# A change to a kernel

A Trainium2 kernel in raw Bass. Each change is traced through the code before it is run; then its result is given, and at the end why.

## The inputs

From the reference program:

~~~python
kernel_name = 'mk_conv_preact_d4_conv_nchw512_r4_a10635'
~~~

The reference program's inputs, by name, type and shape:

~~~text
x: float32 [4, 128, 16, 16]
L0_conv_Wq: float32 [128, 128]
L0_conv_bq: float32 [128]
L0_conv_Wk: float32 [128, 128]
L0_conv_bk: float32 [128]
L0_conv_Wv: float32 [128, 128]
L0_conv_bv: float32 [128]
L0_conv_Wo: float32 [128, 128]
L0_conv_bo: float32 [128]
L1_conv_conv_w: float32 [128, 8, 3, 3]
L1_conv_bn1_gamma: float32 [128]
L1_conv_bn1_beta: float32 [128]
L1_conv_bn2_gamma: float32 [128]
L1_conv_bn2_beta: float32 [128]
L1_conv_prelu_a: float32 [128]
L2_conv_dw_w: float32 [128, 1, 3, 3]
L2_conv_dw_b: float32 [128]
L2_conv_bn1_g: float32 [128]
L2_conv_bn1_b: float32 [128]
L2_conv_bn1_m: float32 [128]
L2_conv_bn1_v: float32 [128]
L2_conv_pw_w: float32 [128, 128, 1, 1]
L2_conv_pw_b: float32 [128]
L2_conv_bn2_g: float32 [128]
L2_conv_bn2_b: float32 [128]
L2_conv_bn2_m: float32 [128]
L2_conv_bn2_v: float32 [128]
L3_conv_w_qkv: float32 [384, 128]
L3_conv_w_out: float32 [128, 128]
L3_conv_b_out: float32 [128]
~~~

## The kernel

This version passes the check below. Parts that the changes do not touch are left out, as marked.

~~~python
import concourse.bass as bass
from concourse import mybir
from contextlib import ExitStack
B, C, H, W = 4, 128, 16, 16
N = H * W
HALF = N // 2
TAPS = 9
PH, PW = H + 2, W + 2
GN_GROUP = C // 32
CONV_GROUP = C // 16
HEAD = 16
CONV_FAN = CONV_GROUP * TAPS
# ... lines 13 to 29 left out
def build(nc, x, early, late, out):
# ... lines 31 to 39 left out
    with ctx:
        def sb(name, shape, dt=fp32):
            return ctx.enter_context(nc.sbuf_tensor(name, shape, dt))
        def sem(name):
            return ctx.enter_context(nc.semaphore(name))
# ... lines 45 to 133 left out
        vt3 = sb("vt3", [C, B, 2, C])
        kt3 = sb("kt3", [C, B, 2, C])
        ctxT = sb("ctxT", [C, B, C])
        proj = sb("proj", [C, B, C])
        st = sb("gn_stats", [C, 4, B, 6])
        mv = sb("gn_mean_sq", [C, 4, B, 3])
        msq0 = sb("gn_mean_squared", [C, B])
        squares = sb("squares", [C, 2, B, N])
        gs = sb("gn_group", [C, 4, B, 2])
        ve = sb("gn_var_eps", [C, 4, B])
# ... lines 144 to 150 stand in the diff
        bn1_dev_sq = sb("bn1_deviation_sq", [C, B])
        bn1_sq = sb("bn1_mean_sq", [C, B])
        bn1_inv = sb("bn1_inv_var", [C, B])
        bn1_tmp = sb("bn1_products", [C, 2, B])
        bn1_e2 = sb("bn1_e2", [C, 2])
        bn_mv = sb("bn_mean_var", [C, 2, 2])
        bn_ve = sb("bn_var_eps", [C, 2])
        bn_rs = sb("bn_rstd", [C, 2])
        bn_scale = sb("bn_scale", [C, 2])
        bn_shift = sb("bn_shift", [C, 2])
        bn2_st = sb("bn2_stats", [C, B, 6])
        banks = [ctx.enter_context(nc.psum_tensor(f"bank{i}", [C, 512], fp32)) for i in range(8)]
        q_ps, k_ps = banks[0][:, 0:N], banks[1][:, 0:N]
        v_ps = banks[2][:, 0:N]
        s_ps = [banks[3], banks[4]]
        valid_ps = banks[3][:, 0:N]
        pt_ps = banks[5]
        o_ps = [banks[i][:, 0:N] for i in (6, 0, 6, 1)]
        setup_ps = banks[6]
        warm_ps = banks[4]
        conv_ps = [banks[i][:, 0:N] for i in (0, 1, 2, 5)]
        dw_ps = [[banks[i][:, 0:N] for i in pair] for pair in ((3, 4), (0, 1))]
        pw_ps = [banks[i][:, 0:N] for i in (6, 2, 3, 4)]
        linear_ps = [banks[3][:, 0:N], banks[4][:, 0:N]]
        late_warm_ps = banks[6]
        gap_warm_ps = banks[5]
        l2_row_ps = banks[4][:, N:N + C]
        k3_ps = [banks[(6, 2)[b % 2]][:, 0:N] for b in range(B)]
        vt_ps = banks[5][:, 0:N]
        kt_ps = banks[1][:, 0:N]
        pj_ps = banks[4][:, 0:C]
        y_ps = [banks[(6, 2)[b % 2]][:, 0:N] for b in range(B)]
        gn_ps = banks[7]
        cx_ps = [banks[(7, 3)[b % 2]][:, 0:C] for b in range(B)]
        x_in = [sem("x_in0"), sem("x_in1")]
        early_in = sem("early_in")
        late_in = sem("late_in")
        halves_in = sem("halves_in")
        stored = sem("stored")
        pool_step = sem("pool_step")
        dve_step = sem("dve_step")
        warm_ready = sem("warm_ready")
        gn_consts = sem("gn_consts")
        pool_consts = sem("pool_consts")
        sum_masks = sem("sum_masks")
        head_mask_ready = sem("head_mask_ready")
        conv_w_ready = sem("conv_w_ready")
# ... lines 198 to 209 left out
        var_ready = [sem(f"var_ready{i}") for i in range(4)]
        rstd_ready = [sem(f"rstd_ready{i}") for i in range(4)]
        t_ready = [sem(f"t_ready{i}") for i in range(4)]
        q_mm, k_mm, v_mm = sem("q_mm"), sem("k_mm"), sem("v_mm")
        q_ready, k_ready, v_ready = sem("q_ready"), sem("k_ready"), sem("v_ready")
        s_mm = sem("s_mm")
        nmax_ready = sem("nmax_ready")
        exp_ready = sem("exp_ready")
        pt_mm, pt_ready = sem("pt_mm"), sem("pt_ready")
        o_mm = sem("o_mm")
# ... lines 220 to 226 stand in the diff
        sign_ready = sem("sign_ready")
        conv_mm = sem("conv_mm")
        bn2_st_ready = sem("bn2_st_ready")
        h1_ready = sem("h1_ready")
        h1_neg_ready = sem("h1_neg_ready")
        bn2_mean_ready, bn2_scale_ready = sem("bn2_mean_ready"), sem("bn2_scale_ready")
        conv_neg_ready, minus_x1_res_ready = sem("conv_neg_ready"), sem("minus_x1_res_ready")
        bn2_diag_ready, linear_mm = sem("bn2_diag_ready"), sem("linear_mm")
        x1_h1_ready = sem("x1_h1_ready")
        x2_ready = sem("x2_ready")
# ... lines 237 to 289 left out
        def _(pool):
            steps = [0]
            def step(ins):
                steps[0] += 1
                ins.then_inc(pool_step, 1)
                pool.wait_ge(pool_step, steps[0])
# ... lines 296 to 322 left out
            for i, name in enumerate(("bv", "bo")):
                ins = nc.gpsimd.tensor_scalar(bias_rows[:, i, :], ones[:, :], ep[:, EC[name]], 0.0,
                                              ALU.mult, ALU.add)
# ... lines 326 to 329 left out
            def x_bias(b):
                pool.wait_ge(setup_done, 2)
                pool.wait_ge(x_in[min(b, 1)], 16)
                nc.gpsimd.tensor_tensor(xb[:, b, :].rearrange("p (a c) -> p a c", a=2),
                                        xs[0][:, b, :].rearrange("p (a c) -> p a c", a=2),
                                        v_bias.unsqueeze(1).to_broadcast([C, 2, C]),
                                        ALU.add).then_inc(xb_ready, 1)
# ... lines 337 to 339 left out
            def conv_weights(taps):
                pool.wait_ge(conv_sign_ready, 1)
                groups = C // CONV_GROUP
                for tap in taps:
                    ins = nc.gpsimd.tensor_tensor(
                        conv_w[:, tap, :].rearrange("p (g o) -> p g o", o=CONV_GROUP),
                        conv_sign[:, tap, :].unsqueeze(1).to_broadcast([C, groups, CONV_GROUP]),
                        conv_mask[:, :].unsqueeze(2).to_broadcast([C, groups, CONV_GROUP]), ALU.mult)
                ins.then_inc(conv_w_ready, 1)
            def x1_sums(b):
# ... lines 350 to 363 stand in the diff
            def l2_constants():
                pool.wait_ge(halves_in, 16 * 13)
                bias, gain, beta, mean, var = (l2p[:, :, i] for i in range(0, 10, 2))
                step(nc.gpsimd.tensor_scalar(l2_ve[:, :], var, 1.0, EPS, ALU.mult, ALU.add))
                step(root(l2_rs[:, :], l2_ve[:, :]))
                nc.gpsimd.tensor_tensor(l2_t[:, :], bias, mean, ALU.subtract)
                step(nc.gpsimd.tensor_tensor(l2_scale[:, :], l2_rs[:, :], gain, ALU.mult))
                step(nc.gpsimd.tensor_tensor(l2_t2[:, :], l2_t[:, :], l2_scale[:, :], ALU.mult))
                step(nc.gpsimd.tensor_tensor(l2_shift[:, :], l2_t2[:, :], beta, ALU.add))
                nc.gpsimd.tensor_scalar(limit1[:, 0:2], l2_shift[:, 0:2], -1.0, DW_THRESH,
                                        ALU.mult, ALU.add)
                nc.gpsimd.tensor_scalar(limit1[:, 2:4], l2_shift[:, 3:5], -1.0, DW_THRESH,
                                        ALU.mult, ALU.add)
                nc.gpsimd.tensor_scalar(limit2[:, :], l2_shift[:, 2:3], -1.0, PW_THRESH,
                                        ALU.mult, ALU.add).then_inc(l2_consts, 1)
            def valid_mask():
                step(nc.gpsimd.memset(valid[:, :, :], 0.0))
                nc.gpsimd.memset(valid[:, 1:H + 1, 1:W + 1], 1.0)
                nc.gpsimd.tensor_scalar(group_sum[:, :], group_avg[:, :], 1.0 / N, 0.0,
                                        ALU.mult, ALU.add).then_inc(sum_masks, 1)
            def group_swaps():
                there = group_swap[:, :].rearrange("p (h s o) -> p s h o", h=2, s=2)
                here = group_avg[:, :].rearrange("p (h s o) -> p s h o", h=2, s=2)
                for side in range(2):
                    ins = nc.gpsimd.tensor_scalar(there[:, side], here[:, 1 - side], 1.0 / N, 0.0,
                                                  ALU.mult, ALU.add)
# ... lines 390 to 396 left out
            def gn2_mean_diag(p):
                pool.wait_ge(group_read[2], p + 1)
                nc.gpsimd.tensor_tensor(
                    mean_diag[:, p, :, :], ident_tile[:, :].unsqueeze(1).to_broadcast([C, 2, TILE]),
                    gs2[:, p, 4:6].unsqueeze(2).to_broadcast([C, 2, TILE]),
                    ALU.mult).then_inc(mean_diag_ready, 1)
            def gn2_scale(p):
# ... lines 404 to 406 left out
                step(nc.gpsimd.tensor_tensor(ve2[:, p, :], gs2[:, p, 1:4:2], gs2_sq[:, p, :],
                                             ALU.subtract))
# ... lines 409 to 411 left out
            def x3_sum_less_floor(b):
                pool.wait_ge(x3_ready, b + 1)
                nc.gpsimd.tensor_scalar(mv[:, 3, b, 0:1], floor[:, b:b + 1], -float(N),
                                        x3_sum[:, b:b + 1], ALU.mult,
                                        ALU.add).then_inc(x3_sum_ready, 1)
            def mean_with_floor(b):
                pool.wait_ge(group_read[3], b + 1)
                nc.gpsimd.tensor_tensor(mean_floor[:, b:b + 1], gs[:, 3, b, 0:1], floor[:, b:b + 1],
                                        ALU.add).then_inc(mean_floor_ready, 1)
# ... lines 421 to 430 left out
            def out_bias_less_floor(b):
                pool.wait_ge(floor_ready, b + 1)
                nc.gpsimd.tensor_tensor(out_bias[:, b:b + 1], lp[:, LC["b_out"]], floor[:, b:b + 1],
                                        ALU.subtract).then_inc(out_bias_ready, 1)
# ... lines 435 to 443 left out
            conv_weights(range(0, 3))
            x_bias(1)
            conv_weights(range(3, 6))
            x1_sums(0)
            x_bias(2)
            conv_weights(range(6, TAPS))
            x_bias(3)
            x1_sums(1)
            gn_root(1, 0)
# ... lines 453 to 469 stand in the diff
            x3_sum_less_floor(1)
            mean_with_floor(0)
            gn_root(3, 0)
            mean_with_floor(1)
            gn_root(3, 1)
            norm_bias_out(1)
            out_bias_less_floor(2)
            x3_sum_less_floor(2)
            out_bias_less_floor(3)
# ... lines 479 to 488 left out
        def _(act):
# ... lines 490 to 508 left out
            def q_out(b):
                act.wait_ge(q_mm, b + 1)
                nc.scalar.activation(q[:, b, :], q_ps, ACT.Identity,
                                     bias=bq_s[:, :], scale=SCALE).then_inc(q_ready, 1)
# ... lines 513 to 518 left out
            def v_out(b):
                act.wait_ge(v_mm, b + 1)
                nc.scalar.activation(vt[:, b, :, :].rearrange("p a c -> p (a c)"), v_ps,
                                     ACT.Copy).then_inc(v_ready, 1)
            def x1_square(b):
                act.wait_ge(x1_ready, 2 * b + 2)
                nc.scalar.activation(squares[:, 0, b, :], xs[1][:, b, :], ACT.Square,
                                     accum_out=mv[:, 1, b, 2:3]).then_inc(x1_square_ready, 1)
# ... lines 527 to 557 left out
            def square_sum2(b):
                act.wait_ge(x2_ready, b + 1)
                nc.scalar.activation(squares[:, 0, b, :].rearrange("p (h w) -> p h w", h=H),
                                     x2_inside[:, b], ACT.Square,
                                     accum_out=mv[:, 2, b, 2:3]).then_inc(stats_ready[2], 1)
            def square_sum3(b):
                act.wait_ge(x3_ready, b + 1)
                nc.scalar.activation(squares[:, 1, b, :], xs[3][:, b, :], ACT.Square,
                                     bias=floor[:, b:b + 1], scale=-1.0,
                                     accum_out=mv[:, 3, b, 2:3]).then_inc(stats_ready[3], 1)
# ... lines 568 to 584 left out
            def softmax3(b):
                act.wait_ge(nmax3_ready, b + 1)
                nc.scalar.activation(e3[:, b, :], k3_ps[b], ACT.Exp, bias=nmax3[:, b:b + 1],
                                     accum_out=sum3[:, b:b + 1]).then_inc(e3_ready, 1)
            def q3_out(b):
                act.wait_ge(q3_mm, b + 1)
                nc.scalar.activation(q3[:, b, :], q_ps, ACT.Copy).then_inc(q3_done[b], 1)
            def v3_out(b):
                act.wait_ge(vt3_mm, b + 1)
                nc.scalar.activation(vt3[:, b, :, :].rearrange("p a c -> p (a c)"), vt_ps,
                                     ACT.Copy).then_inc(vt3_ready, 1)
            def kt3_out(b):
                act.wait_ge(kt3_mm, b + 1)
                nc.scalar.activation(kt3[:, b, :, :].rearrange("p a c -> p (a c)"), kt_ps,
                                     ACT.Copy).then_inc(kt3_ready, 1)
            def project_out(b):
                act.wait_ge(pj_mm, b + 1)
                act.wait_ge(rinv3_ready, b + 1)
                nc.scalar.activation(proj[:, b, :], pj_ps, ACT.Copy,
                                     scale=rinv3[:, b:b + 1]).then_inc(pj_ready, 1)
            act.wait_ge(setup_done, 1)
            dw_diagonal(0)
            dw_diagonal(1)
# ... lines 608 to 618 stand in the diff
            q_out(2)
            dw_diagonal(7)
            dw_diagonal(8)
            prob_out(0)
            q_out(3)
            softmax(1)
            softmax(2)
            prob_out(1)
            x1_square(0)
            softmax(3)
# ... lines 629 to 643 left out
            negative_part(1)
            negative_part(2)
            square_sum2(0)
            negative_part(3)
            square_sum2(1)
            square_sum2(2)
            square_sum2(3)
            relu1(0, 0)
            relu1(0, 1)
            square_sum3(0)
# ... lines 654 to 678 stand in the diff
        @block.vector
        def _(dve):
            steps = [0]
            made = {}
            def square(image):
                return image.rearrange("p (h w) -> p h w", h=H)
            def step(ins, *name):
                steps[0] += 1
                made[name] = steps[0]
                ins.then_inc(dve_step, 1)
            def settle(*name):
                dve.wait_ge(dve_step, made[name])
# ... lines 691 to 693 left out
            def tile_consts():
                dve.wait_ge(pool_consts, 1)
                nc.vector.tensor_reduce(ident_tile[:, :],
                                        ident[:, :].rearrange("p (g o) -> p o g", g=TILES),
                                        X_AXIS, ALU.add).then_inc(ident_tile_ready, 1)
            def gn_stats(layer, b):
                step(nc.vector.bn_stats(st[:, layer, b, :], xs[layer][:, b, :]), "stats", layer, b)
            def gn_aggr(layer, b):
                settle("stats", layer, b)
                step(nc.vector.bn_aggr(mv[:, layer, b, 0:2], st[:, layer, b, :]), "aggr", layer, b)
            def gn_mean_sq(layer, b):
                settle("aggr", layer, b)
                nc.vector.scalar_tensor_tensor(
                    out=mv[:, layer, b, 2:3], in0=mv[:, layer, b, 0:1], scalar=mv[:, layer, b, 0:1],
                    in1=mv[:, layer, b, 1:2], op0=ALU.mult, op1=ALU.add).then_inc(stats_ready[layer], 1)
            def group_out(layer, b):
                dve.wait_ge(group_ready[layer], b + 1)
                nc.vector.tensor_tensor(gs[:, layer, b, :], gn_ps[:, 0:2], eps_row[:, 0:2],
                                        ALU.add).then_inc(group_read[layer], 1)
            def group_var(layer, b):
                dve.wait_ge(group_read[layer], b + 1)
                g = gs[:, layer, b, :]
                nc.vector.scalar_tensor_tensor(
                    out=ve[:, layer, b:b + 1], in0=g[:, 0:1], scalar=g[:, 0:1], in1=g[:, 1:2],
                    op0=ALU.mult, op1=ALU.subtract, reverse1=True).then_inc(var_ready[layer], 1)
            def normalise(layer, b, dst, roots_done):
# ... lines 720 to 723 left out
                nc.vector.tensor_scalar(dst, xs[layer][:, b, :], mean, rstd[:, layer, b:b + 1],
                                        ALU.subtract, ALU.mult).then_inc(
# ... lines 726 to 734 left out
            group_out(0, 0)
            gn_stats(0, 2)
            group_var(0, 0)
# ... lines 738 to 741 left out
            settle("aggr", 0, B - 1)
            step(nc.vector.tensor_tensor(msq0[:, 1:B], mv[:, 0, 1:B, 0], mv[:, 0, 1:B, 0], ALU.mult),
                 "msq0")
            settle("msq0")
            nc.vector.tensor_tensor(mv[:, 0, 1:B, 2], mv[:, 0, 1:B, 1], msq0[:, 1:B],
                                    ALU.add).then_inc(stats_ready[0], 1)
            def other_group_vars():
                dve.wait_ge(group_ready[0], 2)
                nc.vector.tensor_tensor(
                    gs[:, 0, 1:B, :], gn_ps[:, 0:2 * (B - 1)].rearrange("p (b f) -> p b f", f=2),
                    eps_row[:, 0:2].unsqueeze(1).to_broadcast([C, B - 1, 2]),
                    ALU.add).then_inc(group_read[0], 1)
# ... lines 754 to 756 left out
                settle("gm_sq")
                nc.vector.tensor_tensor(ve[:, 0, 1:B], gs[:, 0, 1:B, 1], msq0[:, 1:B],
                                        ALU.subtract).then_inc(var_ready[0], 1)
            w_out = lp[:, LC["conv_out"]]
            def sw_stats():
                dve.wait_ge(late_in, 16)
                step(nc.vector.bn_stats(sw_st[:, :], w_out), "sw_st")
                step(nc.vector.tensor_scalar(one_minus_a[:, :], lp[:, LC["prelu"]], -1.0, 1.0,
                                             ALU.mult, ALU.add), "one_minus_a")
            def sw_aggr():
                settle("sw_st")
                step(nc.vector.bn_aggr(sw_mv[:, :], sw_st[:, :]), "sw_mv")
            def sw_variance():
                settle("sw_mv")
                nc.vector.tensor_scalar(sw_var[:, :], sw_mv[:, 1:2], CONV_FAN / (CONV_FAN - 1.0),
                                        None, ALU.mult).then_inc(sw_var_ready, 1)
                step(nc.vector.tensor_scalar(sw_dev[:, :], w_out, sw_mv[:, 0:1], None, ALU.subtract),
                     "sw_dev")
            def sw_abs_sum():
                settle("sw_dev")
                step(nc.vector.tensor_reduce(sw_abs[:, :], sw_dev[:, :], X_AXIS, ALU.add,
                                             apply_absolute_value=True), "sw_abs")
            def sw_scale():
                dve.wait_ge(sw_rstd_ready, 1)
                settle("sw_abs")
                step(nc.vector.tensor_scalar(sw[:, :], sw_abs[:, :], 1.0 / CONV_FAN, sw_rstd[:, :],
                                             ALU.mult, ALU.mult), "sw")
            def sw_products():
                settle("sw")
# ... lines 786 to 790 left out
            def k_out(b):
                dve.wait_ge(k_mm, b + 1)
                nc.vector.tensor_scalar(k[:, b, :], k_ps, ep[:, EC["bk"]], None,
                                        ALU.add).then_inc(k_ready, 1)
            def row_max(b):
                dve.wait_ge(s_mm, b + 1)
                nc.vector.tensor_reduce(nmax[:, b, :],
                                        s_ps[b % 2][:, :].rearrange("p (a c) -> p a c", a=2),
                                        X_AXIS, ALU.max, negate=True).then_inc(nmax_ready, 1)
# ... lines 800 to 802 left out
            def x1_out(b):
                dve.wait_ge(o_mm, b + 1)
                dve.wait_ge(xb_ready, b + 1)
                settle("rinv", b)
                for par in range(2):
                    side = slice(par * HALF, (par + 1) * HALF)
                    nc.vector.scalar_tensor_tensor(
                        out=xs[1][:, b, side], in0=o_ps[b][:, side], scalar=rinv[:, b, par:par + 1],
                        in1=xb[:, b, side], op0=ALU.mult, op1=ALU.add,
                        accum_out=x1_sum[:, b, par:par + 1]).then_inc(x1_ready, 1)
            def v_late_out(b):
                dve.wait_ge(v_mm, b + 1)
                nc.vector.tensor_copy(vt[:, b, :, :].rearrange("p a c -> p (a c)"),
# ... lines 816 to 824 stand in the diff
                step(nc.vector.reciprocal(bn1_inv[:, :], ve[:, 1, :]), "bn1_inv")
                settle("bn1_dev")
# ... lines 827 to 832 stand in the diff
                step(nc.vector.scalar_tensor_tensor(
                    out=bn1_tmp[:, 0, :], in0=bn1_sq[:, :], scalar=1.0 / B, in1=bn1_inv[:, :],
                    op0=ALU.mult, op1=ALU.mult, accum_out=bn1_e2[:, 0:1]), "bn1_e2")
            def bn1_mean():
                dve.wait_ge(rstd_ready[1], B)
                step(nc.vector.scalar_tensor_tensor(
                    out=bn1_tmp[:, 1, :], in0=bn1_dev[:, :], scalar=1.0 / B, in1=rstd[:, 1, :],
                    op0=ALU.mult, op1=ALU.mult, accum_out=bn_mv[:, 0, 0:1]), "bn_mv", 0)
                settle("bn1_e2")
                step(nc.vector.tensor_scalar(bn1_e2[:, 1:2], bn1_e2[:, 0:1], EPS, None, ALU.add),
                     "bn1_e2_eps")
            def bn1_var():
                settle("bn1_e2_eps")
                mean = bn_mv[:, 0, 0:1]
                nc.vector.scalar_tensor_tensor(
                    out=bn_ve[:, 0:1], in0=mean, scalar=mean, in1=bn1_e2[:, 1:2], op0=ALU.mult,
                    op1=ALU.subtract, reverse1=True).then_inc(bn_var_ready, 1)
            def bn_scale_out(i):
                dve.wait_ge(bn_rstd_ready, i + 1)
                if i == 1:
                    settle("sw_gamma")
# ... lines 854 to 859 left out
            def bn2_minus_shift():
                dve.wait_ge(bn2_scale_ready, 1)
                nc.vector.scalar_tensor_tensor(
                    out=bn_shift[:, 1:2], in0=bn_mv[:, 1, 0:1], scalar=bn_scale[:, 1:2],
                    in1=lp[:, LC["bn2_beta"]], op0=ALU.mult,
                    op1=ALU.subtract).then_inc(bn_shift_ready, 1)
            def bn_shift_out(i):
                settle("bn_scale", i)
                beta = lp[:, LC["bn1_beta"]]
                nc.vector.scalar_tensor_tensor(
                    out=bn_shift[:, i:i + 1], in0=bn_mv[:, i, 0:1], scalar=bn_scale[:, i:i + 1],
                    in1=beta, op0=ALU.mult, op1=ALU.subtract, reverse1=True).then_inc(bn_shift_ready, 1)
# ... lines 872 to 878 left out
            def bn2_var():
                dve.wait_ge(bn2_mean_ready, 1)
                settle("sw_sq")
                nc.vector.tensor_scalar(bn_ve[:, 1:2], bn_mv[:, 1, 1:2], sw_sq[:, :], EPS,
                                        ALU.mult, ALU.add).then_inc(bn_var_ready, 1)
            def linear_parts():
                dve.wait_ge(t_ready[1], 2)
                step(nc.vector.tensor_scalar(res_beta[:, :, :], res[:, 0:2, :], lp[:, LC["bn2_beta"]],
                                             None, ALU.add), "res_beta")
                settle("res_beta")
                nc.vector.scalar_tensor_tensor(
                    out=minus_x1_res[:, :, :], in0=xs[1][:, 0:2, :], scalar=-1.0,
                    in1=res_beta[:, :, :], op0=ALU.mult,
                    op1=ALU.subtract).then_inc(minus_x1_res_ready, 1)
            def h1_minus_out(b):
                dve.wait_ge(bn2_scale_ready, 1)
                dve.wait_ge(conv_neg_ready, b + 1)
                nc.vector.scalar_tensor_tensor(
                    out=h1[:, b, :], in0=conv_neg[:, b, :], scalar=bn_scale[:, 1:2],
                    in1=res_beta[:, b, :], op0=ALU.mult, op1=ALU.subtract).then_inc(h1_ready, 1)
            def h1_out(b):
                dve.wait_ge(bn2_scale_ready, 1)
                nc.vector.scalar_tensor_tensor(
                    out=h1[:, b, :], in0=conv_ps[b], scalar=bn_scale[:, 1:2], in1=res[:, b, :],
                    op0=ALU.mult, op1=ALU.add).then_inc(h1_ready, 1)
            def x1_h1_out(b):
                dve.wait_ge(bn_shift_ready, 2)
                dve.wait_ge(h1_ready, b + 1)
                nc.vector.scalar_tensor_tensor(
                    out=x1_h1[:, b, :], in0=h1[:, b, :], scalar=bn_shift[:, 1:2],
                    in1=xs[1][:, b, :], op0=ALU.subtract, op1=ALU.add).then_inc(x1_h1_ready, 1)
            def x2_first_out(b):
                dve.wait_ge(h1_neg_ready, b + 1)
                dve.wait_ge(linear_mm, b + 1)
                if b == 0:
                    settle("x2_border")
                nc.vector.scalar_tensor_tensor(
                    out=x2_inside[:, b], in0=square(h1_neg[:, b, :]), scalar=one_minus_a[:, :],
                    in1=square(linear_ps[b]), op0=ALU.mult, op1=ALU.subtract,
                    accum_out=mv[:, 2, b, 0:1]).then_inc(x2_ready, 1)
            def x2_out(b):
                dve.wait_ge(h1_neg_ready, b + 1)
                dve.wait_ge(x1_h1_ready, b - 1)
                nc.vector.scalar_tensor_tensor(
                    out=x2_inside[:, b], in0=square(h1_neg[:, b, :]), scalar=one_minus_a[:, :],
                    in1=square(x1_h1[:, b, :]), op0=ALU.mult, op1=ALU.add,
                    accum_out=mv[:, 2, b, 0:1]).then_inc(x2_ready, 1)
            def means2(p):
                dve.wait_ge(group_ready[2], p + 1)
                nc.vector.tensor_tensor(gs2[:, p, :], gn_ps[:, 0:6], eps_row[:, :],
                                        ALU.add).then_inc(group_read[2], 1)
# ... lines 930 to 943 left out
            def prune1_weights(p, r):
                dve.wait_ge(h2_max_ready, 2 * p + (1 if r == 1 else 2))
                if p == 0 and r == 1:
                    dve.wait_ge(pw_scaled_ready, 1)
                nc.vector.scalar_tensor_tensor(
                    out=pw_kept[:, p, r, :], in0=amax1[:, p, r:r + 1].to_broadcast([C, C]),
                    scalar=limit1[:, 2 * p + r:2 * p + r + 1], in1=pw_scaled[:, 2 * p + r, :], op0=ALU.is_ge,
                    op1=ALU.mult).then_inc(pwT_ready, 1)
# ... lines 952 to 955 left out
            def prune2_floor(b):
                settle("amax", b)
                nc.vector.scalar_tensor_tensor(
                    out=floor[:, b:b + 1], in0=amax[:, b:b + 1], scalar=limit2[:, :],
                    in1=l2_shift[:, 2:3], op0=ALU.is_lt,
                    op1=ALU.subtract).then_inc(floor_ready, 1)
            def x3_out(b):
                dve.wait_ge(floor_ready, b + 1)
                nc.vector.scalar_tensor_tensor(
                    out=square(xs[3][:, b, :]), in0=square(pw_ps[b]), scalar=floor[:, b:b + 1],
                    in1=x2_inside[:, b], op0=ALU.max, op1=ALU.add,
                    accum_out=x3_sum[:, b:b + 1]).then_inc(x3_ready, 1)
            def norm3(b):
                normalise(3, b, t3[:, b, :], b + 1)
            def q3_out(b):
                dve.wait_ge(q3_mm, b + 1)
                nc.vector.tensor_copy(q3[:, b, :], q_ps).then_inc(q3_done[b], 1)
            def k3_max(b):
                dve.wait_ge(k3_mm, b + 1)
                nc.vector.tensor_reduce(nmax3[:, b:b + 1], k3_ps[b], X_AXIS, ALU.max,
                                        negate=True).then_inc(nmax3_ready, 1)
            def context_out(b):
                dve.wait_ge(cx_mm, b + 1)
                if b == 0:
                    dve.wait_ge(head_mask_ready, 1)
                nc.vector.tensor_tensor(ctxT[:, b, :], cx_ps[b], head_mask[:, :],
                                        ALU.mult).then_inc(cx_ready, 1)
            def x4_out(b):
                dve.wait_ge(y3_mm, b + 1)
                dve.wait_ge(out_bias_ready, b + 1)
                nc.vector.scalar_tensor_tensor(out=xs[4][:, b, :], in0=y_ps[b],
                                               scalar=out_bias[:, b:b + 1], in1=xs[3][:, b, :],
                                               op0=ALU.add, op1=ALU.add).then_inc(x4_ready, 1)
            sw_stats()
            sw_aggr()
            k_out(0)
            other_group_vars()
            sw_variance()
            sw_abs_sum()
            norm0(1)
            norm0(2)
            row_max(0)
# ... lines 998 to 1007 stand in the diff
            x1_out(0)
            rinv_out(2)
            row_max(3)
            v_late_out(2)
            rinv_out(3)
            x1_out(1)
            v_late_out(3)
            group_out(1, 0)
            group_var(1, 0)
            x1_out(2)
            group_out(1, 1)
# ... lines 1019 to 1027 stand in the diff
            norm1(2)
            bn1_mean()
            bn1_var()
            norm1(3)
            bn_scale_out(0)
            bn_shift_out(0)
            linear_parts()
            pw_scale()
            bn2_stats(0)
            bn2_stats(1)
# ... lines 1038 to 1044 left out
            bn2_minus_shift()
            h1_out(2)
            x2_first_out(0)
            x2_first_out(1)
            h1_out(3)
            x1_h1_out(2)
            x1_h1_out(3)
            x2_out(2)
            x2_out(3)
            means2(0)
# ... lines 1055 to 1098 stand in the diff
            x4_out(3)
        @block.tensor
        def _(pe):
            def keep_warm(count, bank=warm_ps):
                for _ in range(count):
                    nc.tensor.matmul(bank[:, 0:N], warm[:, 0:C], warm[:, :],
                                     start=True, stop=True)
            last_in_bank7 = []
            def take_bank7(read, count):
                if last_in_bank7:
                    pe.wait_ge(*last_in_bank7.pop())
                last_in_bank7.append((read, count))
            def group_means(layer, b):
                if layer == 0:
                    pe.wait_ge(stats_ready[0], 1)
                else:
                    pe.wait_ge(sum_masks, 1)
                    pe.wait_ge(x1_square_ready, b + 1)
                    pe.wait_ge(x1_sum_ready, b + 1)
                take_bank7(group_read[layer], b + 1)
                nc.tensor.matmul(gn_ps[:, 0:2], (group_avg, group_sum)[layer][:, :],
                                 mv[:, layer, b, 0:3:2],
                                 start=True, stop=True).then_inc(group_ready[layer], 1)
# ... lines 1122 to 1131 left out
            def other_group_means():
                pe.wait_ge(stats_ready[0], 2)
                take_bank7(group_read[0], 2)
                nc.tensor.matmul(gn_ps[:, 0:2 * (B - 1)].rearrange("p (b f) -> p b f", f=2),
                                 group_avg[:, :], mv[:, 0, 1:B, 0:3:2],
# ... lines 1137 to 1149 left out
            def project_v(b):
# ... lines 1151 to 1153 left out
                elif b < 3:
# ... lines 1155 to 1162 left out
            def scores(b):
                pe.wait_ge(q_ready, b + 1)
                pe.wait_ge(k_ready, b + 1)
                if b >= 2:
                    pe.wait_ge(exp_ready, 2 * (b - 1))
                for par in range(2):
                    ins = nc.tensor.matmul(s_ps[b % 2][:, par * N:(par + 1) * N], q[:, b, par:N:2],
                                           k[:, b, :], start=True, stop=True)
                ins.then_inc(s_mm, 1)
# ... lines 1172 to 1181 left out
            def attend(b):
# ... lines 1183 to 1189 left out
                elif b == 2:
                    pe.wait_ge(x1_ready, 2)
                elif b == 3:
# ... lines 1193 to 1232 left out
            def l2_scale_row():
                pe.wait_ge(l2_diag_ready, 1)
                pe.wait_ge(exp_ready, 2 * B)
                nc.tensor.matmul(l2_row_ps, ones[:, :], l2_diag[:, :], start=True,
                                 stop=True).then_inc(l2_row_mm, 1)
# ... lines 1238 to 1255 left out
            def group_means2(p):
                pe.wait_ge(sum_masks, 1)
                pe.wait_ge(group_swap_ready, 1)
                pe.wait_ge(stats_ready[2], 2 * p + 2)
                take_bank7(group_read[2], p + 1)
                nc.tensor.matmul(gn_ps[:, 4:6], group_sum[:, :], mv[:, 2, 2 * p:2 * p + 2, 0],
                                 start=True, stop=True)
                sums = (group_sum, group_swap)[p]
                for i in range(2):
                    to = slice(i * HALFC, (i + 1) * HALFC)
                    for r in range(2):
                        ins = nc.tensor.matmul(gn_ps[to, 2 * r:2 * r + 2],
                                               sums[:, r * HALFC:(r + 1) * HALFC],
                                               mv[:, 2, 2 * p + i, 0:3:2], start=True, stop=True)
                ins.then_inc(group_ready[2], 1)
# ... lines 1271 to 1280 left out
            def group_means3(b):
                pe.wait_ge(stats_ready[3], b + 1)
                pe.wait_ge(x3_sum_ready, b + 1)
                take_bank7(group_read[3], b + 1)
                nc.tensor.matmul(gn_ps[:, 0:2], group_sum[:, :], mv[:, 3, b, 0:3:2], start=True,
                                 stop=True).then_inc(group_ready[3], 1)
# ... lines 1287 to 1302 left out
            def project_k3(b):
                pe.wait_ge(t3_ready[b], 1)
                if b < 2:
                    pe.wait_ge(x3_ready, b + 1)
                else:
                    pe.wait_ge(e3_ready, b - 1)
                nc.tensor.matmul(k3_ps[b], wqkv[1], t3[:, b, :],
                                 start=True, stop=True).then_inc(k3_mm, 1)
            def project_q3(b):
                pe.wait_ge(t3_ready[b], 1)
                if b == 0:
                    pe.wait_ge(h2_ready, 4)
                    pe.wait_ge(h2_max_ready, 4)
                else:
                    pe.wait_ge(q3_done[b - 1], 1)
                nc.tensor.matmul(q_ps, wqkv[0], t3[:, b, :], start=True, stop=True).then_inc(q3_mm, 1)
            def project_v3(b):
                pe.wait_ge(t3_ready[b], 1)
                if b == 0:
                    pe.wait_ge(h1_ready, B)
                else:
                    pe.wait_ge(vt3_ready, b)
                for j in range(2):
                    ins = nc.tensor.matmul(vt_ps[:, j * C:(j + 1) * C], t3[:, b, j * C:(j + 1) * C],
                                           wqkv[2], start=True, stop=True)
                ins.then_inc(vt3_mm, 1)
            def transpose_k(b):
                if b == 0:
                    pe.wait_ge(h2_ready, 4)
                    pe.wait_ge(h2_max_ready, 4)
                else:
                    pe.wait_ge(kt3_ready, b)
                pe.wait_ge(e3_ready, b + 1)
                for j in range(2):
                    ins = nc.tensor.transpose(kt_ps[:, j * C:(j + 1) * C],
                                              e3[:, b, j * C:(j + 1) * C], ident[:, :])
                ins.then_inc(kt3_mm, 1)
            def context(b):
                pe.wait_ge(kt3_ready, b + 1)
                pe.wait_ge(vt3_ready, b + 1)
                if b % 2 == 0:
                    take_bank7(cx_ready, b + 1)
                elif b == 1:
                    pe.wait_ge(x3_ready, 3)
                else:
                    pe.wait_ge(cx_ready, b - 1)
                for j in range(2):
                    ins = nc.tensor.matmul(cx_ps[b], vt3[:, b, j, :], kt3[:, b, j, :],
                                           start=(j == 0), stop=(j == 1))
                ins.then_inc(cx_mm, 1)
            def project_context(b):
                pe.wait_ge(cx_ready, b + 1)
                if b == 0:
                    pe.wait_ge(x3_ready, B)
                else:
                    pe.wait_ge(pj_ready, b)
                nc.tensor.matmul(pj_ps, ctxT[:, b, :], lp[:, LC["woutT"]],
                                 start=True, stop=True).then_inc(pj_mm, 1)
            def output(b):
                pe.wait_ge(q3_done[b], 1)
                pe.wait_ge(pj_ready, b + 1)
                if b < 2:
                    pe.wait_ge(e3_ready, b + 3)
                else:
                    pe.wait_ge(x4_ready, b - 1)
                nc.tensor.matmul(y_ps[b], proj[:, b, :], q3[:, b, :],
                                 start=True, stop=True).then_inc(y3_mm, 1)
            pe.wait_ge(warm_ready, 1)
            keep_warm(14)
            pe.wait_ge(gn_consts, 1)
            group_means(0, 0)
            keep_warm(5)
            fold_weights()
            keep_warm(2)
            project_k(0)
            other_group_means()
            fold_bias()
            project_q(0)
            project_v(0)
            scores(0)
# ... lines 1383 to 1392 stand in the diff
            attend(0)
            transpose_prob(1)
            scores(3)
            project_v(2)
            transpose_prob(2)
            attend(1)
            project_v(3)
            group_means(1, 0)
            transpose_prob(3)
            attend(2)
# ... lines 1403 to 1414 stand in the diff
            valid_taps(7)
            valid_taps(8)
            keep_warm(10, late_warm_ps)
            conv(0)
            conv(1)
            conv(2)
            conv(3)
            pe.wait_ge(pw_scaled_ready, 1)
            keep_warm(11)
            known_linear_part(0)
            known_linear_part(1)
            conv_linear_part(0)
            conv_linear_part(1)
            keep_warm(4, late_warm_ps)
# ... lines 1429 to 1437 stand in the diff
            depthwise(0, 8)
            less_mean(0)
            depthwise(1, 0)
            group_means2(1)
            depthwise(1, 1)
            depthwise(1, 2)
            pointwise(0)
            depthwise(1, 3)
            depthwise(1, 4)
# ... lines 1447 to 1489 stand in the diff
    import concourse.bacc as bacc
    from concourse.bass_utils import run_bass_kernel_spmd
    def arr(name):
        return np.ascontiguousarray(np.asarray(inputs[name]))
    def col(*names):
        return np.stack([arr(n) for n in names], axis=1)
    conv = arr("L1_conv_conv_w").reshape(C // CONV_GROUP, CONV_GROUP, CONV_GROUP, TAPS)
    early = [arr("L0_conv_Wq").T, arr("L0_conv_Wk").T, arr("L0_conv_Wv"), arr("L0_conv_Wo").T,
             col("L0_conv_bq", "L0_conv_bk", "L0_conv_bv", "L0_conv_bo")]
# ... lines 1499 to 1514 left out
~~~

## The check

Each version is built for the chip and then run in the instruction-level simulator with its race detector on. The run must end, and the outputs must be finite and agree with the reference within bounds. A version can fail by a data race, a semaphore race, a deadlock, NaN or inf, wrong values, a read of memory that it has not written, or a refusal by the build. The simulator fills memory that was never written with NaN and refuses most reads of bytes that still belong to an earlier tile.

## Change 1, to the kernel above

~~~diff
--- before.py
+++ after.py
@@ -144,7 +144,6 @@
         rstd = sb("gn_rstd", [C, 4, B])
         x1_sum = sb("x1_half_sum", [C, B, 2])
         bn1_m = sb("bn1_mean", [C, B])
-        bn1_e = sb("bn1_mean_square", [C, B])
         bn1_msq = sb("bn1_squared_mean", [C, B])
         bn1_v = sb("bn1_channel_var", [C, B])
         bn1_dev = sb("bn1_deviation", [C, B])
@@ -220,7 +219,6 @@
         xb_ready = sem("xb_ready")
         v_late_ready = sem("v_late_ready")
         x1_square_ready, x1_sum_ready = sem("x1_square_ready"), sem("x1_sum_ready")
-        x1_channel_ready = sem("x1_channel_ready")
         x1_ready = sem("x1_ready")
         bn_var_ready, bn_rstd_ready = sem("bn_var_ready"), sem("bn_rstd_ready")
         bn_shift_ready = sem("bn_shift_ready")
@@ -350,14 +348,6 @@
                 pool.wait_ge(x1_ready, 2 * b + 2)
                 nc.gpsimd.tensor_tensor(mv[:, 1, b, 0:1], x1_sum[:, b, 0:1], x1_sum[:, b, 1:2],
                                         ALU.add).then_inc(x1_sum_ready, 1)
-            def x1_channel_stats():
-                pool.wait_ge(x1_sum_ready, B)
-                pool.wait_ge(x1_square_ready, B)
-                step(nc.gpsimd.tensor_scalar(bn1_m[:, :], mv[:, 1, :, 0], 1.0 / N, 0.0, ALU.mult, ALU.add))
-                nc.gpsimd.tensor_scalar(bn1_e[:, :], mv[:, 1, :, 2], 1.0 / N, 0.0, ALU.mult, ALU.add)
-                step(nc.gpsimd.tensor_tensor(bn1_msq[:, :], bn1_m[:, :], bn1_m[:, :], ALU.mult))
-                nc.gpsimd.tensor_tensor(bn1_v[:, :], bn1_e[:, :], bn1_msq[:, :],
-                                        ALU.subtract).then_inc(x1_channel_ready, 1)
             def sw_root():
                 pool.wait_ge(sw_var_ready, 1)
                 root(sw_rstd[:, :], sw_var[:, :]).then_inc(sw_rstd_ready, 1)
@@ -453,17 +443,16 @@
             x1_sums(2)
             gn_root(1, 1)
             x1_sums(3)
-            x1_channel_stats()
             gn_root(1, 2)
             gn_root(1, 3)
             bn_root(0)
             group_swaps()
             head_masks()
             bn_root(1)
+            gn2_mean_diag(0)
             gn2_scale(0)
-            gn2_mean_diag(0)
+            gn2_mean_diag(1)
             gn2_scale(1)
-            gn2_mean_diag(1)
             out_bias_less_floor(0)
             x3_sum_less_floor(0)
             out_bias_less_floor(1)
@@ -608,11 +597,11 @@
             dw_diagonal(2)
             dw_diagonal(3)
             setup_out()
+            q_out(0)
             dw_diagonal(4)
+            v_out(0)
             dw_diagonal(5)
             dw_diagonal(6)
-            q_out(0)
-            v_out(0)
             q_out(1)
             softmax(0)
             v_out(1)
@@ -654,25 +643,25 @@
             square_sum3(1)
             relu1(1, 0)
             relu1(1, 1)
+            v3_out(0)
             norm3_first(1)
-            v3_out(0)
+            softmax3(0)
             q3_out(0)
+            kt3_out(0)
             square_sum3(2)
-            softmax3(0)
             square_sum3(3)
-            kt3_out(0)
             softmax3(1)
             v3_out(1)
-            q3_out(1)
             kt3_out(1)
             project_out(0)
+            q3_out(1)
             softmax3(2)
             v3_out(2)
             kt3_out(2)
             softmax3(3)
+            project_out(1)
             v3_out(3)
             kt3_out(3)
-            project_out(1)
             project_out(2)
             q3_out(3)
             project_out(3)
@@ -816,9 +805,21 @@
                                       v_ps).then_inc(v_late_ready, 1)
             def norm1(b):
                 normalise(1, b, res[:, b, :], b + 1)
+            def x1_channel_mean():
+                dve.wait_ge(x1_sum_ready, B)
+                step(nc.vector.tensor_scalar(bn1_m[:, :], mv[:, 1, :, 0], 1.0 / N, None, ALU.mult),
+                     "bn1_m")
+                settle("bn1_m")
+                step(nc.vector.tensor_tensor(bn1_msq[:, :], bn1_m[:, :], bn1_m[:, :], ALU.mult),
+                     "bn1_msq")
+            def x1_channel_var():
+                dve.wait_ge(x1_square_ready, B)
+                settle("bn1_msq")
+                step(nc.vector.scalar_tensor_tensor(
+                    out=bn1_v[:, :], in0=mv[:, 1, :, 2], scalar=1.0 / N, in1=bn1_msq[:, :],
+                    op0=ALU.mult, op1=ALU.subtract), "bn1_v")
             def bn1_mean_sq():
                 dve.wait_ge(group_read[1], B)
-                dve.wait_ge(x1_channel_ready, 1)
                 step(nc.vector.tensor_tensor(bn1_dev[:, :], bn1_m[:, :], gs[:, 1, :, 0], ALU.subtract),
                      "bn1_dev")
                 dve.wait_ge(var_ready[1], B)
@@ -827,6 +828,7 @@
                 step(nc.vector.tensor_tensor(bn1_dev_sq[:, :], bn1_dev[:, :], bn1_dev[:, :], ALU.mult),
                      "bn1_dev_sq")
                 settle("bn1_dev_sq")
+                settle("bn1_v")
                 step(nc.vector.tensor_tensor(bn1_sq[:, :], bn1_dev_sq[:, :], bn1_v[:, :], ALU.add),
                      "bn1_sq")
                 settle("bn1_sq")
@@ -998,10 +1000,10 @@
             k_out(1)
             norm0(3)
             rinv_out(0)
+            row_max(1)
             k_out(2)
             sw_scale()
             sw_products()
-            row_max(1)
             k_out(3)
             row_max(2)
             rinv_out(1)
@@ -1019,9 +1021,11 @@
             norm1(0)
             group_var(1, 1)
             x1_out(3)
+            group_out(1, 2)
             norm1(1)
-            group_out(1, 2)
             group_var(1, 2)
+            x1_channel_mean()
+            x1_channel_var()
             group_out(1, 3)
             group_var(1, 3)
             bn1_mean_sq()
@@ -1055,44 +1059,44 @@
             prune1_max(0, 1)
             prune1_weights(0, 1)
             prune1_max(0, 0)
+            prune1_weights(0, 0)
             means2(1)
-            prune1_weights(0, 0)
             prune2_max(0)
             prune2_floor(0)
             prune2_max(1)
             x3_out(0)
             prune2_floor(1)
             x3_out(1)
+            group_out(3, 0)
+            group_var(3, 0)
             prune1_max(1, 1)
-            group_out(3, 0)
+            group_out(3, 1)
+            norm3(0)
+            group_var(3, 1)
             prune1_weights(1, 1)
-            group_var(3, 0)
             prune1_max(1, 0)
-            group_out(3, 1)
             prune1_weights(1, 0)
-            group_var(3, 1)
-            norm3(0)
+            k3_max(0)
             prune2_max(2)
             prune2_floor(2)
             prune2_max(3)
             x3_out(2)
             prune2_floor(3)
-            k3_max(0)
             x3_out(3)
             k3_max(1)
             group_out(3, 2)
             group_var(3, 2)
+            context_out(0)
             group_out(3, 3)
             group_var(3, 3)
             norm3(2)
-            context_out(0)
+            norm3(3)
             k3_max(2)
-            norm3(3)
             context_out(1)
             k3_max(3)
+            q3_out(2)
             x4_out(0)
             context_out(2)
-            q3_out(2)
             context_out(3)
             x4_out(1)
             x4_out(2)
@@ -1383,10 +1387,10 @@
             project_q(1)
             project_k(1)
             project_v(1)
+            scores(1)
             project_q(2)
             project_k(2)
             transpose_prob(0)
-            scores(1)
             project_q(3)
             project_k(3)
             scores(2)
@@ -1403,12 +1407,12 @@
             group_means(1, 1)
             attend(3)
             valid_taps(0)
+            group_means(1, 2)
+            l2_scale_row()
             valid_taps(1)
-            l2_scale_row()
-            group_means(1, 2)
+            group_means(1, 3)
             valid_taps(2)
             valid_taps(3)
-            group_means(1, 3)
             valid_taps(4)
             valid_taps(5)
             valid_taps(6)
@@ -1429,9 +1433,9 @@
             depthwise(0, 0)
             depthwise(0, 1)
             depthwise(0, 2)
+            group_means2(0)
             depthwise(0, 3)
             depthwise(0, 4)
-            group_means2(0)
             depthwise(0, 5)
             depthwise(0, 6)
             depthwise(0, 7)
@@ -1447,43 +1451,41 @@
             depthwise(1, 5)
             depthwise(1, 6)
             depthwise(1, 7)
+            group_means3(0)
             depthwise(1, 8)
             less_mean(1)
-            keep_warm(5, gap_warm_ps)
-            group_means3(0)
-            keep_warm(4, gap_warm_ps)
             group_means3(1)
-            keep_warm(4, gap_warm_ps)
+            keep_warm(7, gap_warm_ps)
+            project_v3(0)
+            project_k3(0)
             pointwise(1)
-            project_v3(0)
             project_q3(0)
-            project_k3(0)
+            transpose_k(0)
             project_k3(1)
             project_v3(1)
             project_q3(1)
+            context(0)
             group_means3(2)
-            transpose_k(0)
             group_means3(3)
-            context(0)
+            project_context(0)
             transpose_k(1)
             project_k3(2)
-            project_context(0)
             project_v3(2)
+            project_k3(3)
             context(1)
-            project_k3(3)
+            project_q3(2)
             transpose_k(2)
             output(0)
             project_v3(3)
+            project_context(1)
+            transpose_k(3)
             context(2)
-            transpose_k(3)
-            project_context(1)
-            project_q3(2)
+            project_q3(3)
+            output(1)
             context(3)
             project_context(2)
-            project_q3(3)
-            output(1)
+            output(2)
             project_context(3)
-            output(2)
             output(3)
 def kernel(**inputs):
     import numpy as np
~~~

### Trace

1. The diff, hunk by hunk.
 - Drops buffer `bn1_e` and semaphore `x1_channel_ready`.
 - Pool: drops `x1_channel_stats` and its call; puts `gn2_mean_diag(p)` before `gn2_scale(p)`.
 - ACT, early: `q_out(0)` and `v_out(0)` move up between `dw_diagonal` calls. Late: `v3_out(0)`, `softmax3(0)`, `kt3_out(0)`, `q3_out(1)` and `project_out(1)` move.
 - DVE: adds `x1_channel_mean` and `x1_channel_var` (`bn1_m`, `bn1_msq`, `bn1_v`), and a `settle("bn1_v")`.
 - DVE order: `row_max(1)`, `group_out(1, 2)`, `prune1_weights(0, 0)`, `group_out(3, 0)`, `group_out(3, 1)`, `norm3(0)`, `norm3(3)`, `k3_max(0)`, `context_out(0)` and `q3_out(2)` move.
 - PE order: `scores(1)` (bank 4), `group_means(1, 2)` and `(1, 3)` (bank 7), `l2_scale_row`, `group_means2(0)`, `group_means3(0)`, one warm-up run in place of three (bank 5), and the whole layer-3 tail. `context(0)` now precedes `group_means3(2)`.

2. The removed Pool block carried `x1_sum_ready >= B` and `x1_square_ready >= B`. Do the new readers have them? `x1_channel_mean` waits `dve.wait_ge(x1_sum_ready, B)` before reading `mv[:, 1, :, 0]`. `x1_channel_var` waits `x1_square_ready, B` before reading `mv[:, 1, :, 2]`. `bn1_msq` is read after `settle("bn1_msq")`, and `bn1_v` after `settle("bn1_v")`. `bn1_mean_sq` reads `bn1_m`, settled inside `x1_channel_mean`. The value is sum_sq/N - mean², as before. All operands are SBUF, and each instruction has at most two tensor inputs.

3. Can the new DVE waits block? `x1_sums(3)` on Pool needs `x1_ready >= 8` from `x1_out(3)`, earlier on DVE. Pool's preceding `gn_root(1, 1)` presumably waits `var_ready[1]`, given by `group_var(1, 1)`, also before `x1_out(3)`. Its body is left out. Nothing printed makes a cycle here.

4. `scores(1)` before `project_q(2)`: it waits q_ready 2 and k_ready 2. `q_out(1)` precedes `softmax(0)` on ACT, and `k_out(1)` precedes `rinv_out(0)` on DVE. It writes bank 4, whose previous printed users are warm-up matmuls on the same engine. `row_max(1)` waits s_mm 2, which now comes from a PE instruction before `project_k(2)`, so moving it before `k_out(2)` makes no cycle. The next `s_ps[1]` writer, `scores(3)`, waits exp_ready 4. ACT's `q_out(0)` still follows `setup_out()`.

5. `group_means(1, 2)` pops `(group_read[1], 2)`, supplied by `group_out(1, 1)` before `x1_out(3)`. `group_means(1, 3)` pops count 3, supplied by `group_out(1, 2)`, now before `norm1(1)`. `group_out(1, 2)` needs three sums and three squares, none of which waits on `norm1(1)`. `l2_scale_row` keeps its own exp_ready wait.

6. `group_means2(0)` moved up waits stats_ready[2] >= 2. `square_sum2(1)` follows x2_ready 2, and these do not depend on `depthwise(0, 3)` in printed lines. `group_means2(1)` pops `(group_read[2], 1)` from `means2(0)`. On Pool, `gn2_mean_diag` carries its own `group_read[2]` wait.

7. `group_means3(0)` before `depthwise(1, 8)`: it pops `(group_read[2], 2)`, given by `means2(1)`, and waits stats_ready[3] 1 and x3_sum_ready 1. `x3_out(0)` uses bank 6 from `pointwise(0)`, which is earlier on PE. `square_sum3(0)` precedes the second pair of `relu1` on ACT. `group_means3(1)` pops `(group_read[3], 1)`, from DVE's `group_out(3, 0)`, now right after `x3_out(1)`. It leaves `(group_read[3], 2)` pending. DVE's `group_out(3, 1)` supplies that. These progress.

8. Layer-3 middle. `norm3(0)` gives `t3_ready[0]`. PE runs `project_v3(0)`, `project_k3(0)` (bank 6 after x3_ready 1), then `pointwise(1)`. DVE's `k3_max(0)` waits k3_mm 1, issued before `pointwise(1)`, so no cycle. ACT runs `v3_out(0)`, `norm3_first(1)`, `softmax3(0)` (nmax3_ready 1), `q3_out(0)`, `kt3_out(0)`; PE's `transpose_k(0)` waits e3_ready 1, which ACT can give. `project_k3(1)`, `project_v3(1)` and `project_q3(1)` follow, with `q3_done[0]` met.

9. Now `context(0)` on PE. It waits kt3_ready 1 and vt3_ready 1, both attainable. Since `b % 2 == 0` it calls `take_bank7(cx_ready, b + 1)`: it pops `(group_read[3], 2)`, met, and appends `(cx_ready, 1)`. Its matmuls write `cx_ps[0]`, bank 7, and raise cx_mm to 1.

10. Next on PE is `group_means3(2)`. Its waits are stats_ready[3] >= 3 and x3_sum_ready >= 3, attainable after `x3_out(2)`. Then `take_bank7(group_read[3], 3)` pops `(cx_ready, 1)` and executes `pe.wait_ge(cx_ready, 1)`. Who raises cx_ready? The printed increment is in `context_out`: `head_mask[:, :], ALU.mult).then_inc(cx_ready, 1)`.

11. Is `context_out(0)` reachable on DVE by then? The DVE order after the change is `x3_out(3)`, `k3_max(1)`, `group_out(3, 2)`, `group_var(3, 2)`, `context_out(0)`. `group_out(3, 2)` begins with `dve.wait_ge(group_ready[3], b + 1)`, that is >= 3. `group_ready[3]` stands at 2 after `group_means3(0)` and `(1)`; the third increment is the matmul in `group_means3(2)`.

12. So PE holds at cx_ready >= 1 before the matmul that gives group_ready[3] = 3, and DVE holds at group_ready[3] >= 3 before the instruction that gives cx_ready = 1. The engines take their waits in queue order, and both sequences are fully printed there. In the earlier order both `group_means3(2)` and `group_means3(3)` came before `context(0)`, so the bank-7 record was `(group_read[3], 2)` at that point, and `context(0)` then popped `(group_read[3], 4)`.

13. Could ACT or Pool break the cycle? ACT only raises kt3_ready, e3_ready and stats_ready; Pool only x3_sum_ready and related counts. Neither raises cx_ready or group_ready[3] in a printed line. ACT would then stall too, at `softmax3(2)` or before.

14. Remaining places, briefly: the single `keep_warm(7, gap_warm_ps)` writes bank 5, whose conv reader `h1_out(3)` is long complete through the x2 and x3 chain. Later moves of `q3_out(2)`, `project_out(1)` and `output` lie behind the stall.

15. Forecast: the printed lines up to the layer-3 tail show no race. The certain failure on every schedule is the PE and DVE cycle through `cx_ready` and `group_ready[3]`, created by placing `context(0)` before `group_means3(2)` while `context_out(0)` stays after `group_out(3, 2)`. The run is expected to stop in deadlock.

Verdict before the run: it deadlocks (chance of passing: 2 in 100).

### Result

The version deadlocked.

~~~text
DeadlockException: Deadlock detected!
simulate(): machine quiescent with 19 timeline(s) still parked — deadlock:
  core 0 I-1274: parked on SemWait { wait: SyncWait { sync_type: semaphore, id: 209, ant_name: Some("cx_ready"), wait_mode: sem_ge_imm, wait_value: Some(1), wait_reg: None }, receive_overhead_ns: 29 }
  core 0 I-232: parked on SemWait { wait: SyncWait { sync_type: semaphore, id: 135, ant_name: Some("group_read3"), wait_mode: sem_ge_imm, wait_value: Some(3), wait_reg: None }, receive_overhead_ns: 35 }
  core 0 I-377: parked on SemWait { wait: SyncWait { sync_type: semaphore, id: 206, ant_name: Some("kt3_mm"), wait_mode: sem_ge_imm, wait_value: Some(2), wait_reg: None }, receive_overhead_ns: 8 }
[cut]
~~~

## Trying a fix

Step 12 found this fault: `cx_ready` at 1 is PE's wait in `group_means3(2)`. The `group_read3` wait at 3 is likely Pool's, behind `group_out(3, 2)`; `kt3_mm` at 2 is ACT's `kt3_out(1)`. PE must follow DVE's bank-7 order, so `context(0)` goes between `group_means3(2)` and `group_means3(3)`.

~~~diff
--- before.py
+++ after.py
@@ -1465,6 +1465,6 @@
             project_v3(1)
             project_q3(1)
+            group_means3(2)
             context(0)
-            group_means3(2)
             group_means3(3)
             project_context(0)
~~~

`group_means3(2)` then pops `group_read[3]` at 2, `context(0)` at 3, `group_means3(3)` pops `cx_ready` at 1, and `context(2)` pops `group_read[3]` at 4. DVE supplies these in the same order, so bank 7 stays guarded. The printed tail traces through to `output(3)` without a cycle. The risk is a race hidden behind the stall, or the left-out Pool lines that likely give `rinv3_ready`; neither looks probable. Chance of passing: 92 in 100.

The patched version passed the check.

The pass confirms that bank 7 can go to `group_means3(2)`, `context(0)`, then `group_means3(3)`; the patched version was not run on a chip. It cures the cycle and keeps the rest of the change. It gives up `context(0)` ahead of `group_means3(2)`. The try's "PE must follow" is too strong: in the printed lines, DVE's `context_out(0)` could move before `group_out(3, 2)` instead. That `rinv3_ready` comes from Pool was a guess at left-out lines.

## Why change 1 failed

The rule comes from the code: `take_bank7` ties each bank-7 user on PE to the reader of the previous one, so that reader has to stand on its engine ahead of anything that needs the waiting matmul. Before the change both remaining `group_means3` calls preceded `context(0)`, and `context_out(0)` followed `group_out(3, 3)`, so the orders agreed. A chip would hang too (not run): the Trainium skill's page on debugging hangs lists unsatisfiable semaphore waits as a cause.

The trace in hindsight. The forecast of a deadlock was right. Steps 9 to 12 decided it, following the bank-7 record through `context(0)`. Step 13 is false in "ACT only raises kt3_ready, e3_ready and stats_ready": its late functions also raise `vt3_ready`, `q3_done` and `pj_ready`. None of these is `cx_ready` or `group_ready[3]`, so the conclusion stands. Its stall "at `softmax3(2)` or before" is settled as the wait in `kt3_out(1)`. Step 3 rested on the left-out body of `gn_root`, and step 8 on `norm3_first(1)`, also left out; PE reaching the bank-7 wait settles both. Steps 4 to 8 and 14 left the rest of the new order open or brief; the patched version's pass covers it, the moves behind the stall included.

To carry over. When users of one PSUM bank are reordered on PE, or their readers on another engine, and each user waits for the previous user's reader, replay the handover record in the new order, and check that the reader it names is queued on its engine ahead of anything that needs the waiting matmul.
